# A change to a kernel

A Trainium2 kernel in raw Bass. Each change is traced through the code before it is run; then its result is given, and at the end why.

## The inputs

From the reference program:

~~~python
kernel_name = 'mk_prb_d1_jaxref_r8_3d02a6'
~~~

The reference program's inputs, by name, type and shape:

~~~text
L0_attn_x: float32 [2, 2048, 128]
L0_attn_W_in: float32 [128, 512]
L0_attn_b_in: float32 [512]
L0_attn_W_x: float32 [256, 32]
L0_attn_b_x: float32 [32]
L0_attn_W_dt: float32 [256, 256]
L0_attn_b_dt: float32 [256]
L0_attn_W_out: float32 [256, 128]
L0_attn_b_out: float32 [128]
L0_attn_A_log: float32 [256, 16]
L0_attn_D_param: float32 [256]
L0_ffn_router_w: float32 [128, 8]
L0_ffn_router_b: float32 [8]
L0_ffn_routed_w1: float32 [8, 128, 64]
L0_ffn_routed_w3: float32 [8, 128, 64]
L0_ffn_routed_w2: float32 [8, 64, 128]
L0_ffn_shared_w1: float32 [2, 128, 64]
L0_ffn_shared_w3: float32 [2, 128, 64]
L0_ffn_shared_w2: float32 [2, 64, 128]
~~~

## The kernel

This version passes the check below. Parts that the changes do not touch are left out, as marked.

~~~python
import concourse.bass as bass
from concourse import mybir
from contextlib import ExitStack
F32 = mybir.dt.float32
BF16 = mybir.dt.bfloat16
U32 = mybir.dt.uint32
ALU = mybir.AluOpType
ACT = mybir.ActivationFunctionType
EXP_LN_SET = "natural_log_exp_and_others"
P = 128
BATCH, SEQ, D = 2, 2048, 128
INNER, STATES = 256, 16
KD = INNER // P
EXPERTS, SHARED, H = 8, 2, 64
EPT = P // H
RT = EXPERTS // EPT
ET = (EXPERTS + SHARED) // EPT
CHUNK = 512
NT = CHUNK // P
CHUNKS = BATCH * SEQ // CHUNK
CPB = SEQ // CHUNK
PARTS = 3
BC = 2 * STATES
SPREAD = PARTS * (BC + EXPERTS)
EPS = 1e-5
# ... lines 26 to 46 stand in the diff
    def __add__(self, d):
        return Chunk(self.k + d, self.turn)
    def count(self, per, more):
        v = per * self.k + more
        return v if self.turn is None else self.turn * (2 * per) + v
    @property
    def index(self):
        return self.count(1, 0)
    def since(self, k):
        return self.turn is not None or self.k >= k
# ... lines 57 to 60 left out
    def real(self):
        return self.turn is not None or 0 <= self.k < CHUNKS
class Steps:
    def __init__(self):
        self.n, self.turn, self.per = 0, None, 0
    def next(self):
        self.n += 1
        return self.n if self.turn is None else self.turn * self.per + self.n
    def enter(self, turn, per):
        self.turn, self.per, self.base = turn, per, self.n
    def leave(self, turns):
        assert self.n - self.base == self.per, (self.n - self.base, self.per)
        self.n, self.turn = self.base + turns * self.per, None
def job_before(n, job):
    i = JOBS.index(job) - JOB_BANKS
    while True:
        m = n if i >= 0 else n + -1
        before = JOBS[i % len(JOBS)]
        if before == "--" or not job_lives(m, before):
            i -= JOB_BANKS
            if m.turn is None and m.k < 0:
                return None
            if i < -len(JOBS):
                return None
            continue
        return m, before
def job_lives(n, job):
    return n.turn is not None or (0 <= n.k - 2 < CHUNKS if job[0] == "O" else n.real)
def at_state(c, slot, ahead):
    return c + (slot + ahead) // STATES, (slot + ahead) % STATES
def mixed_layer_program(nc, x, W_in, b_in, W_x, b_x, W_dt, b_dt, W_out, b_out, A_log, D_param,
# ... lines 92 to 96 left out
    with ctx:
        def sb(name, shape, dt=F32):
            return ctx.enter_context(nc.sbuf_tensor(name, shape, dt))
        def pb(name, shape):
            return ctx.enter_context(nc.psum_tensor(name, shape, F32))
        def sem(name):
            return ctx.enter_context(nc.semaphore(name))
        w_in = sb("w_in", [P, 2 * INNER])
        w_x3 = sb("w_x3", [P, KD, PARTS * BC])
        w_dt = sb("w_dt", [P, KD, INNER])
        w_out = sb("w_out", [P, KD, D])
        w_r = sb("w_r", [P, EXPERTS])
        w1 = sb("w1", [P, EXPERTS + SHARED, H])
        w3 = sb("w3", [P, EXPERTS + SHARED, H])
        w2 = sb("w2", [P, ET, D])
# ... lines 112 to 114 left out
        bias_out = sb("bias_out", [P, D])
        bias_r = sb("bias_r", [P, EXPERTS])
        d_par = sb("d_par", [P, KD])
        a_log = sb("a_log", [P, KD, STATES])
        a_neg = sb("a_neg", [P, KD, STATES])
        ident = sb("ident", [P, P])
        selector = sb("selector", [SPREAD, BC + RT, P], BF16)
        rows = sb("rows", [SPREAD, BC + EXPERTS])
        part_mask = sb("part_mask", [SPREAD, 2])
# ... lines 124 to 129 stand in the diff
        x_res = sb("x_res", [P, NT, D])
        stats = sb("stats", [P, NT, 6])
# ... lines 132 to 137 stand in the diff
        top = sb("top", [P, NT, 8])
        top_at = sb("top_at", [P, NT, 8], U32)
        top_f = sb("top_f", [P, NT, 2])
# ... lines 141 to 150 stand in the diff
        hid = sb("hid", [P, 2, ET, CHUNK])
        rest = sb("rest", [SPREAD, CHUNK])
        part = sb("part", [SPREAD, CHUNK], BF16)
        parts = sb("parts", [SPREAD, 2, CHUNK], BF16)
        soft = sb("soft", [P, KD, CHUNK])
        dt = sb("dt", [P, 2, KD, CHUNK])
        dtu = sb("dtu", [P, 2, KD, CHUNK])
        yz = sb("yz", [P, KD, CHUNK])
# ... lines 159 to 172 stand in the diff
        s_first = sem("first_loads")
        s_weights = sem("weights_loaded")
        s_small = sem("small_loaded")
        s_selector = sem("selector_made")
        s_x = [sem("x_even_loaded"), sem("x_odd_loaded")]
        s_res = sem("residual_loaded")
        s_half = sem("minus_half_set")
        s_nobias = sem("gates_bias_zeroed")
        s_a = sem("a_ready")
# ... lines 182 to 194 stand in the diff
        s_A = sem("w1_done")
        s_up = sem("w1_read")
        s_silu = sem("silu_done")
        s_upsilu = sem("up_silu_done")
        s_X = sem("x_dbl_done")
# ... lines 200 to 212 left out
        s_Bps = sem("b_spread")
        s_Cps = sem("c_spread")
        s_Gps = sem("gate_spread")
        s_Bsb = sem("b_copied")
        s_Csb = sem("c_copied")
        s_bxd = sem("bx_by_dve")
        s_bxp = sem("bx_by_pool")
        s_decay = sem("decay_ready")
        s_scan = sem("scanned")
# ... lines 222 to 224 left out
        s_skip = sem("skip_added")
        s_yz = sem("yz_ready")
# ... lines 227 to 230 left out
        s_dve = sem("dve_step")
        s_act = sem("act_step")
        block = ctx.enter_context(nc.Block())
        def whole_run(eng, main, steps=None, per=0):
# ... lines 235 to 237 left out
            with eng.Fori(0, pairs) as turn:
                if steps:
                    steps.enter(turn, per)
                main(Chunk(1, turn))
                main(Chunk(2, turn))
                if steps:
                    steps.leave(pairs)
# ... lines 245 to 247 left out
        def _(sp):
            def load_x(c):
                if c.since(2):
                    sp.wait_ge(s_xn, c.count(1, -1))
                sp.dma_start(x_t[:, c.parity], x_v[c.index]).then_inc(s_x[c.parity], 16)
            def rows_in_and_out(c):
                if c.since(1):
                    sp.wait_ge(s_out, c.count(NT, 0))
                    sp.dma_start(out_v[(c + -1).index], out_sb[:]).then_inc(s_sent, 16)
                    sp.wait_ge(s_sent, c.count(16, 0))
                sp.dma_start(x_res[:], x_v[c.index]).then_inc(s_res, 16)
            load_x(Chunk(0))
            sp.dma_start(ident[:], ident_c).then_inc(s_ident, 16)
            for dst, src in [
                (w_r[:], router_w), (w_in[:], W_in), (iota[:], iota_c),
                (w1[:, 0:EXPERTS, :], routed_w1.rearrange("e d h -> d e h")),
                (w1[:, EXPERTS:, :], shared_w1.rearrange("e d h -> d e h")),
            ]:
                sp.dma_start(dst, src).then_inc(s_first, 16)
            for dst, src in [
                (rows[:], rows_c), (part_mask[:], part_mask_c),
                (w_dt[:], W_dt.rearrange("(k p) n -> p k n", p=P)),
                (w3[:, 0:EXPERTS, :], routed_w3.rearrange("e d h -> d e h")),
                (w3[:, EXPERTS:, :], shared_w3.rearrange("e d h -> d e h")),
                (keep[:], keep_c), (d_par[:], D_param),
                (bias_out[:], b_out.rearrange("(a d) -> a d", a=1).to_broadcast([P, D])),
# ... lines 274 to 276 left out
            ]:
                sp.dma_start(dst, src).then_inc(s_weights, 16)
# ... lines 279 to 287 left out
                rows_in_and_out(Chunk(k))
            sp.wait_ge(s_out, NT * CHUNKS)
            sp.dma_start(out_v[CHUNKS - 1], out_sb[:]).then_inc(s_sent, 16)
            sp.wait_ge(s_sent, 16 * CHUNKS)
        @block.gpsimd
        def _(pool):
            def inverse_deviation(n):
                pool.wait_ge(s_stats, n.count(1, 1))
# ... lines 296 to 301 stand in the diff
                                 ).then_inc(s_selector, 1)
                pool.tensor_copy(selector[:, BC:].rearrange("r j (e h) -> r (j e) h", e=EPT),
                                 rows[:, BC:].unsqueeze(2).to_broadcast([SPREAD, EXPERTS, H])).then_inc(s_selector, 1)
            def dt_times_u(n):
                pool.wait_ge(s_dt, n.count(KD, KD))
                pool.tensor_tensor(dtu[:, n.parity], dt[:, n.parity], xz[:, n.parity, 0:KD],
                                   ALU.mult).then_inc(s_dtu, 1)
            def residual_plus_bias(c):
                pool.wait_ge(s_res, c.count(16, 16))
                pool.tensor_tensor(x_res[:], x_res[:], bias_out[:].unsqueeze(1).to_broadcast([P, NT, D]),
                                   ALU.add).then_inc(s_resid, 1)
            def bx(c, s):
                k = POOL_B.index(s)
# ... lines 315 to 327 stand in the diff
                pool.wait_ge(s_scan, c.count(KD * STATES, KD * (s + 1)))
                if s >= Y_RING or c.since(1):
                    pool.wait_ge(s_sum, c.count(STATES, s + 1 - Y_RING))
                pool.tensor_tensor(hc[:, s % Y_RING], h_ring[:, :, s % H_RING],
                                   c_sb[:, s % C_RING].unsqueeze(1).to_broadcast([P, KD, CHUNK]),
                                   ALU.mult).then_inc(s_hc, 1)
            def main(c):
                for slot in range(STATES):
                    n = c + 1
# ... lines 337 to 361 stand in the diff
                act.wait_ge(s_small, 16 * N_SMALL)
                nc.scalar.activation(a_neg[:], a_log[:], ACT.Exp).then_inc(s_a, 1)
                act.wait_ge(s_a, 1)
                nc.scalar.activation(a_neg[:], a_neg[:], ACT.Copy, scale=-1.0).then_inc(s_a, 1)
            def input_projection(n, m):
                if m == 0 and n.since(2):
                    act.wait_ge(s_yz, n.count(1, -1))
                if m == 0 and n.first:
                    decay_rates()
                act.wait_ge(s_Z, n.count(2 * KD, m + 1))
                nc.scalar.activation(xz[:, n.parity, m], job_ps[BANK[f"Z{m}"]][:], ACT.Identity,
                                     bias=bias_in[:, m:m + 1]).then_inc(s_xz, 1)
            def expert_up(n, j):
                act.wait_ge(s_A, n.count(ET, j + 1))
                nc.scalar.copy(up[:, j], job_ps[BANK[f"A{j}"]][:]).then_inc(s_up, 1)
            def first_part(n):
                if n.first:
                    act.wait_ge(s_nobias, 1)
                act.wait_ge(s_X, n.count(1, 1))
                nc.scalar.activation(rest[:], job_ps[BANK["X0"]][0:SPREAD, :], ACT.Identity,
                                     bias=bias_x3[:, 0:1]).then_inc(s_xdbl, 1)
                act.wait_ge(s_xdbl, n.count(1, 1))
                nc.scalar.copy(part[:], rest[:]).then_inc(s_p1, 1)
            def second_part(n):
                act.wait_ge(s_r1, n.count(1, 1))
                nc.scalar.copy(part[:], rest[:]).then_inc(s_p2, 1)
            def softplus_begin(n, k):
                ps = job_ps[BANK[f"D{k}"]]
                act.wait_ge(s_D, n.count(KD, k + 1))
                nc.scalar.activation(soft[:, k], ps[:], ACT.Abs, bias=bias_dt[:, k:k + 1]).then_inc(s_act, 1)
                nc.scalar.activation(dt[:, n.parity, k], ps[:], ACT.Relu, bias=bias_dt[:, k:k + 1]).then_inc(s_relu, 1)
            def softplus_end(n, k):
                act.wait_ge(s_act, steps.next())
                nc.scalar.activation(soft[:, k], soft[:, k], ACT.Exp, scale=-1.0).then_inc(s_act, 1)
                act.wait_ge(s_act, steps.next())
                nc.scalar.activation(soft[:, k], soft[:, k], ACT.Ln, bias=1.0).then_inc(s_soft, 1)
            def silu_xz(n):
                act.wait_ge(s_xz, n.count(2 * KD, 2 * KD))
                nc.scalar.activation(xz[:, n.parity], xz[:, n.parity], ACT.Silu).then_inc(s_silu, 1)
                nc.scalar.preload_act_table_set(EXP_LN_SET)
            def silu_up(n):
                act.wait_ge(s_up, n.count(ET, ET))
# ... lines 404 to 420 stand in the diff
                if s >= C_RING or c.since(1):
                    act.wait_ge(s_hc, c.count(STATES, s + 1 - C_RING))
                nc.scalar.copy(c_sb[:, s % C_RING], c_ps[:]).then_inc(s_Csb, 1)
# ... lines 424 to 462 stand in the diff
                            silu_xz(n)
                        if slot == SILU_UP:
                            silu_up(n)
            small = [
                (bias_in[:], b_in),
                (bias_r[:], router_b.rearrange("(a d) -> a d", a=1).to_broadcast([P, EXPERTS])),
            ]
            small += [(w_x3[:, :, q * BC:(q + 1) * BC], W_x.rearrange("(k p) n -> p k n", p=P)) for q in range(PARTS)]
            small += [(bias_x3[q * BC:(q + 1) * BC, :], b_x.rearrange("(n a) -> n a", a=1)) for q in range(PARTS)]
            small += [(bias_dt[:], b_dt), (a_log[:], A_log.rearrange("(k p) s -> p k s", p=P))]
            assert len(small) == N_SMALL
            for dst, src in small:
                act.dma_start(dst, src).then_inc(s_small, 16)
            nc.scalar.preload_act_table_set(EXP_LN_SET)
            whole_run(act, main, steps, ACT_STEPS)
        @block.vector
# ... lines 479 to 486 stand in the diff
                loaded = 16 * (n.k // 2 + 1)
                dve.wait_ge(s_x[n.parity], loaded if n.turn is None else n.turn * 16 + loaded)
                for t in range(NT):
                    ins = V.bn_stats(stats[:, t], x_t[:, n.parity, t])
                ins.then_inc(s_dve, 1)
                dve.wait_ge(s_dve, steps.next())
                V.memset(seat[:], 0.0)
# ... lines 494 to 505 stand in the diff
                    dve.wait_ge(s_first, 16 * N_FIRST)
                dve.wait_ge(s_R, n.count(1, 1))
                V.tensor_tensor(logits[:], job_ps[BANK["R0"]][:, 0:NT * EXPERTS].rearrange("p (t e) -> p t e", t=NT),
                                every_tile(bias_r[:]), ALU.add).then_inc(s_logits, 1)
                dve.wait_ge(s_logits, n.count(1, 1))
                V.memset(seat[:], 0.0)
                for t in range(NT):
                    ins = V.max(top[:, t], logits[:, t])
                ins.then_inc(s_dve, 1)
# ... lines 515 to 539 stand in the diff
                dve.wait_ge(s_p1, n.count(1, 1))
                V.scalar_tensor_tensor(rest[:], part[:], part_mask[:, 0:1], rest[:], ALU.mult, ALU.add).then_inc(s_r1, 1)
            def take_part_2(n):
                dve.wait_ge(s_p2, n.count(1, 1))
                V.scalar_tensor_tensor(parts[:, n.parity], part[:], part_mask[:, 1:2], rest[:],
                                       ALU.mult, ALU.add).then_inc(s_parts, 1)
            def softplus_sum(n, k):
                dve.wait_ge(s_soft, n.count(KD, k + 1))
                V.tensor_tensor(dt[:, n.parity, k], dt[:, n.parity, k], soft[:, k], ALU.add).then_inc(s_dt, 1)
            def hidden(n, j):
# ... lines 550 to 552 left out
                V.tensor_tensor(hid[:, n.parity, j], job_ps[BANK[f"M{j}"]][:], up[:, j], ALU.mult).then_inc(s_hid, 1)
            def gated(n, j):
                dve.wait_ge(s_Gps, n.count(RT, j + 1))
                dve.wait_ge(s_hid, n.count(ET, j + 1))
                V.tensor_tensor(hid[:, n.parity, j], job_ps[BANK[f"G{j}"]][:], hid[:, n.parity, j],
                                ALU.mult).then_inc(s_gated, 1)
            def bx(c, s):
                k = DVE_B.index(s)
# ... lines 561 to 579 stand in the diff
                    dve.wait_ge(s_carry, c.count(STATES // H_RING, 1 + extra))
                if s >= H_RING or c.since(1):
# ... lines 582 to 588 stand in the diff
                following = (c + 1).index
# ... lines 590 to 613 stand in the diff
                    take_part_2(n)
                for job, k in [(job, int(job[1])) for job in JOBS if SLOT.get(job) == slot - 1]:
                    if job[0] == "M":
                        hidden(n, k)
                    if job[0] == "G":
                        gated(n, k)
                for k in range(KD):
# ... lines 621 to 649 stand in the diff
        @block.tensor
        def _(pe):
            mm = nc.tensor.matmul
            def bank_for(n, job):
                found = job_before(n, job)
                if found:
                    m, before = found
                    kind, j = before[0], int(before[1])
                    if kind == "T":
# ... lines 659 to 661 left out
                    elif kind == "Z":
                        pe.wait_ge(s_xz, m.count(2 * KD, j + 1))
                    elif kind == "A":
# ... lines 665 to 667 left out
                    elif kind == "X":
                        pe.wait_ge(s_xdbl, m.count(1, 1))
                    elif kind == "D":
# ... lines 671 to 675 left out
                return job_ps[BANK[job]]
            def project_out(c, t, ps):
                if t == 0:
                    pe.wait_ge(s_gated, c.count(RT, RT))
                    pe.wait_ge(s_hid, c.count(ET, ET))
                    pe.wait_ge(s_yz, c.count(1, 1))
                tile = slice(t * P, (t + 1) * P)
                for j in range(ET):
                    mm(ps[:, 0:D], hid[:, c.parity, j, tile], w2[:, j], start=(j == 0), stop=False)
                for k in range(KD):
                    ins = mm(ps[:, 0:D], yz[:, k, tile], w_out[:, k], start=False, stop=(k == KD - 1))
                ins.then_inc(s_O, 1)
            def front_job(n, job):
                ps = bank_for(n, job)
                u = xz[:, n.parity]
                kind, j = job[0], int(job[1])
                if kind == "T" and n.first:
# ... lines 693 to 695 left out
                if kind == "X" and n.first:
                    pe.wait_ge(s_small, 16 * N_SMALL)
                if kind == "D" and n.first:
# ... lines 699 to 701 left out
                if kind == "T":
                    pe.wait_ge(s_xn, n.count(1, 1))
                    for t in range(NT):
                        ins = nc.tensor.transpose(ps[:, t * P:(t + 1) * P], xn[:, t], ident[:])
                    ins.then_inc(s_T, 1)
                if kind == "R":
                    pe.wait_ge(s_xnT, n.count(1, 1))
                    for t in range(NT):
                        ins = mm(ps[:, t * EXPERTS:(t + 1) * EXPERTS], xn_t[:, t * P:(t + 1) * P], w_r[:],
                                 start=True, stop=True)
                    ins.then_inc(s_R, 1)
                if kind == "Z":
                    mm(ps[:], w_in[:, j * P:(j + 1) * P], xn_t[:], start=True, stop=True).then_inc(s_Z, 1)
                if kind == "A":
                    mm(ps[:], w1[:, EPT * j:EPT * (j + 1)], xn_t[:], start=True, stop=True).then_inc(s_A, 1)
                if kind == "O":
                    project_out(n + -2, j, ps)
                if kind == "X":
                    pe.wait_ge(s_silu, n.count(1, 1))
                    pe.wait_ge(s_gates, n.count(1, 1))
                    for k in range(KD):
                        mm(ps[0:PARTS * BC, :], w_x3[:, k], u[:, k], start=(k == 0), stop=(k == KD - 1))
                    for t in range(NT):
                        ins = mm(ps[PARTS * BC:SPREAD, t * P:(t + 1) * P],
                                 gates3[:, t].rearrange("p q e -> p (q e)"), ident[:], start=True, stop=True)
                    ins.then_inc(s_X, 1)
                if kind == "D":
                    for k in range(KD):
                        ins = mm(ps[:], w_dt[:, k, j * P:(j + 1) * P], u[:, k], start=(k == 0), stop=(k == KD - 1))
                    ins.then_inc(s_D, 1)
                if kind == "M":
                    mm(ps[:], w3[:, EPT * j:EPT * (j + 1)], xn_t[:], start=True, stop=True).then_inc(s_M, 1)
                if kind == "G":
                    pe.wait_ge(s_parts, n.count(1, 1))
                    mm(ps[:], selector[:, BC + j], parts[:, n.parity], start=True, stop=True).then_inc(s_Gps, 1)
# ... lines 737 to 749 stand in the diff
                mm(c_ps[:], selector[:, STATES + s], parts[:, c.parity], start=True, stop=True).then_inc(s_Cps, 1)
# ... lines 751 to 757 stand in the diff
            def jobs(n, slot):
                for job in JOBS:
                    if SLOT.get(job) == slot and job_lives(n, job):
# ... lines 761 to 779 stand in the diff
        "L0_ffn_routed_w1", "L0_ffn_routed_w3", "L0_ffn_routed_w2", "L0_ffn_shared_w1", "L0_ffn_shared_w3",
        "L0_ffn_shared_w2"]
def _constants(np):
    rows = np.zeros((SPREAD, BC + EXPERTS), np.float32)
    mask = np.zeros((SPREAD, 2), np.float32)
    for q in range(PARTS):
        for i in range(BC):
            rows[q * BC + i, i] = 1
        for e in range(EXPERTS):
            rows[PARTS * BC + q * EXPERTS + e, BC + e] = 1
        for r in (slice(q * BC, (q + 1) * BC), slice(PARTS * BC + q * EXPERTS, PARTS * BC + (q + 1) * EXPERTS)):
# ... lines 791 to 796 left out
    iota = np.tile(np.arange(EXPERTS, dtype=np.float32), (P, 1))
    return [("ident", np.eye(P, dtype=np.float32)), ("rows", rows), ("part_mask", mask), ("iota", iota),
            ("keep", keep)]
def kernel(**inputs):
# ... lines 801 to 806 left out
    for n in ("L0_attn_b_in", "L0_attn_b_dt", "L0_attn_D_param"):
        data[n] = data[n].reshape(-1, P).T
# ... lines 809 to 812 left out
    args.append(nc.dram_tensor("out_dram", (BATCH, SEQ, D), F32, kind="ExternalOutput").ap())
# ... lines 814 to 816 left out
~~~

## The check

Each version is built for the chip and then run in the instruction-level simulator with its race detector on. The run must end, and the outputs must be finite and agree with the reference within bounds. A version can fail by a data race, a semaphore race, a deadlock, NaN or inf, wrong values, a read of memory that it has not written, or a refusal by the build. The simulator fills memory that was never written with NaN and refuses most reads of bytes that still belong to an earlier tile.

## Change 1, to the kernel above

~~~diff
--- before.py
+++ after.py
@@ -26,21 +26,22 @@
 BIG = 3.4028234e38
 POOL_B = [s for s in range(STATES) if s % 2 == 1]
 DVE_B = [s for s in range(STATES) if s not in POOL_B]
-C_RING, Y_RING, BX_RING, H_RING, DECAY_RING = 4, 4, 2, 8, 4
-assert len(POOL_B) % BX_RING == 0 and len(DVE_B) % BX_RING == 0
+C_RING, Y_RING, B_RING, BX_DVE_RING, BX_POOL_RING, H_RING = 4, 4, 2, 2, 4, 8
+assert len(POOL_B) % BX_POOL_RING == 0 and len(DVE_B) % BX_DVE_RING == 0
 N_FIRST, N_WEIGHTS, N_SMALL = 5, 11, 4 + 2 * PARTS
-ACT_STEPS, DVE_STEPS = 2 * 4, 2 * 6
-SLOT = {"T0": 2, "R0": 3, "Z0": 3, "Z1": 4, "Z2": 4, "Z3": 5, "A0": 5, "O0": 6, "A1": 6, "X0": 7, "A2": 7,
-        "D0": 8, "A3": 8, "D1": 9, "A4": 9, "O1": 9, "O2": 10, "O3": 10, "M0": 11, "G0": 12, "M1": 12,
-        "G1": 13, "M2": 13, "G2": 14, "M3": 14, "G3": 15, "M4": 15}
+ACT_STEPS, DVE_STEPS = 2 * 4, 2 * 2
+SLOT = {"T0": 3, "R0": 4, "Z0": 5, "Z1": 5, "Z2": 6, "Z3": 6, "A0": 7, "A1": 7, "D0": 8, "D1": 9,
+        "A2": 10, "O0": 10, "X0": 11, "A3": 12, "O1": 12, "A4": 13, "O2": 13, "O3": 14, "M0": 15,
+        "M1": 16, "G0": 16, "M2": 17, "G1": 17, "M3": 18, "G2": 18, "M4": 19, "G3": 19}
 JOBS = list(SLOT)
-JOB_BANKS, B_BANKS = 3, 2
+JOB_BANKS = 2
 while len(JOBS) % JOB_BANKS:
     JOBS.append("--")
 BANK = {job: i % JOB_BANKS for i, job in enumerate(JOBS)}
-SPREAD_B, COPY_B, SPREAD_C, COPY_C, DECAY, BX, TIMES_C, SUM = 3, 3, 2, 2, 2, 2, -1, -2
-STATS, RSTD, NORM, SKIP, FINISH_Y, TOP2, RATIO, GATES = 0, 0, 1, 2, 3, 4, 5, 6
-SILU_XZ, REST_1, PART_2, REST_2, DTU, SILU_UP, RESIDUAL = 6, 9, 10, 11, 12, 10, 4
+SPREAD_B, COPY_B, BX, DECAY, SCAN, SPREAD_C, COPY_C, TIMES_C, SUM = 0, -1, -1, -3, -4, -4, -5, -6, -7
+STATS, RSTD, NORM, FINISH_Y = 0, 0, 2, 7
+TOP2, DIFF, RATIO, TOTAL, GATES = 5, 5, 7, 8, 8
+SILU_XZ, DTU, PART_1, REST_1, PART_2, REST_2, SILU_UP, RESIDUAL = 7, 12, 12, 13, 14, 15, 14, 9
 class Chunk:
     def __init__(self, k, turn=None):
         self.k, self.turn, self.parity = k, turn, k % 2
@@ -124,6 +125,7 @@
         iota = sb("iota", [P, EXPERTS])
         keep = sb("keep", [P, 2, CHUNKS])
         minus_half = sb("minus_half", [P, NT])
+        minus_one = sb("minus_one", [P, NT])
         eps = sb("eps", [P, NT])
         seat = sb("seat", [P, 1])
         x_t = sb("x_t", [P, 2, NT, D])
@@ -132,6 +134,8 @@
         mean_var = sb("mean_var", [P, NT, 2])
         var_eps = sb("var_eps", [P, NT])
         rstd = sb("rstd", [P, NT])
+        minus_mean = sb("minus_mean", [P, NT])
+        shift = sb("shift", [P, NT])
         xn = sb("xn", [P, NT, D])
         xn_t = sb("xn_t", [P, CHUNK])
         logits = sb("logits", [P, NT, EXPERTS])
@@ -141,10 +145,8 @@
         diff = sb("diff", [P, NT])
         ratio = sb("ratio", [P, NT])
         total = sb("total", [P, NT])
-        gate_1 = sb("gate_1", [P, NT])
-        gate_2 = sb("gate_2", [P, NT])
-        pick_1 = sb("pick_1", [P, NT, EXPERTS])
-        pick_2 = sb("pick_2", [P, NT, EXPERTS])
+        gate = sb("gate", [P, NT, 2])
+        pick = sb("pick", [P, NT, 2, EXPERTS])
         gates3 = sb("gates3", [P, NT, PARTS, EXPERTS])
         xz = sb("xz", [P, 2, 2 * KD, CHUNK])
         up = sb("up", [P, ET, CHUNK])
@@ -159,14 +161,14 @@
         out_sb = sb("out_sb", [P, NT, D])
         carry = sb("carry", [P, KD, STATES])
         h_ring = sb("h_ring", [P, KD, H_RING, CHUNK])
-        decay_ring = sb("decay_ring", [P, KD, DECAY_RING, CHUNK])
-        bx_dve = sb("bx_dve", [P, BX_RING, KD, CHUNK])
-        bx_pool = sb("bx_pool", [P, BX_RING, KD, CHUNK])
-        b_sb = sb("b_sb", [P, BX_RING, CHUNK])
+        bx_dve = sb("bx_dve", [P, BX_DVE_RING, KD, CHUNK])
+        bx_pool = sb("bx_pool", [P, BX_POOL_RING, KD, CHUNK])
+        b_sb = sb("b_sb", [P, B_RING, CHUNK])
         c_sb = sb("c_sb", [P, C_RING, CHUNK])
         hc = sb("hc", [P, Y_RING, KD, CHUNK])
         y_ps = pb("y_ps", [P, KD, CHUNK])
-        b_ps = [pb(f"b_ps{i}", [P, CHUNK]) for i in range(B_BANKS)]
+        decay_ps = pb("decay_ps", [P, KD, CHUNK])
+        b_ps = pb("b_ps", [P, CHUNK])
         c_ps = pb("c_ps", [P, CHUNK])
         job_ps = [pb(f"job_ps{i}", [P, CHUNK]) for i in range(JOB_BANKS)]
         s_ident = sem("identity_loaded")
@@ -182,13 +184,19 @@
         s_stats = sem("stats_ready")
         s_vareps = sem("var_eps_ready")
         s_rstd = sem("rstd_ready")
+        s_shift = sem("shift_ready")
         s_xn = sem("xn_ready")
         s_T = sem("transposed")
         s_xnT = sem("xn_t_ready")
         s_R = sem("logits_done")
         s_logits = sem("logits_read")
         s_diff = sem("diff_ready")
+        s_top = sem("top_two_found")
         s_ratio = sem("ratio_ready")
+        s_total = sem("total_ready")
+        s_gate1 = sem("gate_1_ready")
+        s_gate2 = sem("gate_2_ready")
+        s_pick = sem("picks_weighted")
         s_gates = sem("gates_ready")
         s_Z = sem("in_proj_done")
         s_xz = sem("in_proj_read")
@@ -296,6 +304,24 @@
                 pool.tensor_tensor(var_eps[:], mean_var[:, :, 1], eps[:], ALU.add).then_inc(s_vareps, 1)
                 pool.wait_ge(s_vareps, n.count(1, 1))
                 pool.tensor_tensor(rstd[:], var_eps[:], minus_half[:], ALU.pow).then_inc(s_rstd, 1)
+                pool.tensor_tensor(minus_mean[:], mean_var[:, :, 0], minus_one[:], ALU.mult)
+                pool.wait_ge(s_rstd, n.count(1, 1))
+                pool.tensor_tensor(shift[:], minus_mean[:], rstd[:], ALU.mult).then_inc(s_shift, 1)
+            def wide(ap):
+                return ap.unsqueeze(3).to_broadcast([P, NT, 2, EXPERTS])
+            def second_less_first(n):
+                pool.wait_ge(s_top, n.count(1, 1))
+                pool.tensor_tensor(diff[:], top[:, :, 1], top[:, :, 0], ALU.subtract).then_inc(s_diff, 1)
+                pool.tensor_copy(top_f[:], top_at[:, :, 0:2]).then_inc(s_diff, 1)
+            def gates(n):
+                pool.wait_ge(s_gate1, n.count(1, 1))
+                pool.tensor_tensor(gate[:, :, 1], ratio[:], gate[:, :, 0], ALU.mult).then_inc(s_gate2, 1)
+                pool.wait_ge(s_gate2, n.count(1, 1))
+                pool.tensor_tensor(pick[:], pick[:], wide(gate[:]), ALU.mult).then_inc(s_pick, 1)
+                pool.wait_ge(s_pick, n.count(1, 1))
+                for q in range(PARTS):
+                    ins = pool.tensor_tensor(gates3[:, :, q], pick[:, :, 0], pick[:, :, 1], ALU.add)
+                ins.then_inc(s_gates, 1)
             def make_selectors():
                 pool.wait_ge(s_weights, 16 * N_WEIGHTS)
                 pool.tensor_copy(selector[:, 0:BC], rows[:, 0:BC].unsqueeze(2).to_broadcast([SPREAD, BC, P])
@@ -315,13 +341,13 @@
                 if k == 0:
                     pool.wait_ge(s_dtu, c.count(1, 1))
                 pool.wait_ge(s_Bsb, c.count(len(POOL_B), k + 1))
-                before = POOL_B[k - BX_RING]
-                if k >= BX_RING:
+                before = POOL_B[k - BX_POOL_RING]
+                if k >= BX_POOL_RING:
                     pool.wait_ge(s_scan, c.count(KD * STATES, KD * (before + 1)))
                 elif c.since(1):
                     pool.wait_ge(s_scan, c.count(KD * STATES, KD * (before + 1 - STATES)))
-                pool.tensor_tensor(bx_pool[:, k % BX_RING], dtu[:, c.parity],
-                                   b_sb[:, k % BX_RING].unsqueeze(1).to_broadcast([P, KD, CHUNK]),
+                pool.tensor_tensor(bx_pool[:, k % BX_POOL_RING], dtu[:, c.parity],
+                                   b_sb[:, k % B_RING].unsqueeze(1).to_broadcast([P, KD, CHUNK]),
                                    ALU.mult).then_inc(s_bxp, 1)
             def h_times_c(c, s):
                 pool.wait_ge(s_Csb, c.count(STATES, s + 1))
@@ -337,25 +363,36 @@
                     d, s = at_state(c, slot, BX)
                     if d.real and s in POOL_B:
                         bx(d, s)
-                    d, s = at_state(c, slot, TIMES_C)
-                    if d.real:
-                        h_times_c(d, s)
                     if slot == RSTD and n.real:
                         inverse_deviation(n)
                         if n.first:
                             make_selectors()
+                    if slot == DIFF and n.real:
+                        second_less_first(n)
+                    if slot == GATES and n.real:
+                        gates(n)
                     if slot == DTU and n.real:
                         dt_times_u(n)
+                    d, s = at_state(c, slot, TIMES_C)
+                    if d.real:
+                        h_times_c(d, s)
                     if slot == RESIDUAL and (c + -1).real:
                         residual_plus_bias(c + -1)
             pool.memset(minus_half[:], -0.5).then_inc(s_half, 1)
             pool.memset(eps[:], EPS).then_inc(s_half, 1)
-            pool.wait_ge(s_half, 2)
+            pool.memset(minus_one[:], -1.0).then_inc(s_half, 1)
+            pool.wait_ge(s_half, 3)
             whole_run(pool, main)
         @block.scalar
         def _(act):
             steps = Steps()
-            def normalised_rows(n):
+            def normalise(n):
+                act.wait_ge(s_shift, n.count(1, 1))
+                for t in range(NT):
+                    ins = nc.scalar.activation(xn[:, t], x_t[:, n.parity, t], ACT.Identity,
+                                               scale=rstd[:, t:t + 1], bias=shift[:, t:t + 1])
+                ins.then_inc(s_xn, 1)
+            def transposed_rows(n):
                 act.wait_ge(s_T, n.count(1, 1))
                 nc.scalar.copy(xn_t[:], job_ps[BANK["T0"]][:]).then_inc(s_xnT, 1)
             def decay_rates():
@@ -404,17 +441,19 @@
                 nc.scalar.activation(up[:], up[:], ACT.Silu).then_inc(s_upsilu, 1)
                 nc.scalar.preload_act_table_set(EXP_LN_SET)
             def gate_ratio(n):
-                act.wait_ge(s_diff, n.count(1, 1))
+                act.wait_ge(s_diff, n.count(2, 2))
                 nc.scalar.activation(ratio[:], diff[:], ACT.Exp).then_inc(s_ratio, 1)
+                act.wait_ge(s_ratio, n.count(1, 1))
+                nc.scalar.activation(total[:], ratio[:], ACT.Identity, bias=1.0).then_inc(s_total, 1)
             def decay(c, s):
                 if s == 0 and c.first:
                     act.wait_ge(s_a, 2)
                 for k in range(KD):
                     if s == 0:
                         act.wait_ge(s_dt, c.count(KD, k + 1))
-                    if s >= DECAY_RING or c.since(1):
-                        act.wait_ge(s_scan, c.count(KD * STATES, KD * (s - DECAY_RING) + k + 1))
-                    nc.scalar.activation(decay_ring[:, k, s % DECAY_RING], dt[:, c.parity, k], ACT.Exp,
+                    if s > 0 or c.since(1):
+                        act.wait_ge(s_scan, c.count(KD * STATES, KD * (s - 1) + k + 1))
+                    nc.scalar.activation(decay_ps[:, k], dt[:, c.parity, k], ACT.Exp,
                                          scale=a_neg[:, k, s:s + 1]).then_inc(s_decay, 1)
             def copy_c(c, s):
                 act.wait_ge(s_Cps, c.count(STATES, s + 1))
@@ -424,39 +463,43 @@
             def copy_b(c, s):
                 k = POOL_B.index(s)
                 act.wait_ge(s_Bps, c.count(STATES, s + 1))
-                if k >= BX_RING or c.since(1):
-                    act.wait_ge(s_bxp, c.count(len(POOL_B), k + 1 - BX_RING))
-                nc.scalar.copy(b_sb[:, k % BX_RING], b_ps[s % B_BANKS][:]).then_inc(s_Bsb, 1)
+                if k >= B_RING or c.since(1):
+                    act.wait_ge(s_bxp, c.count(len(POOL_B), k + 1 - B_RING))
+                nc.scalar.copy(b_sb[:, k % B_RING], b_ps[:]).then_inc(s_Bsb, 1)
+            def evacuate(n, slot):
+                for job in JOBS:
+                    k = int(job[1]) if job in SLOT else None
+                    if SLOT.get(job) != slot - 1:
+                        continue
+                    if job[0] == "T":
+                        transposed_rows(n)
+                    if job[0] == "Z":
+                        input_projection(n, k)
+                    if job[0] == "A":
+                        expert_up(n, k)
+                    if job[0] == "X":
+                        first_part(n)
+                    if job[0] == "D":
+                        softplus_begin(n, k)
+                        softplus_end(n, k)
             def main(c):
+                n = c + 1
                 for slot in range(STATES):
-                    n = c + 1
-                    if n.real:
-                        for job, k in [(job, int(job[1])) for job in JOBS if SLOT.get(job) == slot - 1]:
-                            if job[0] == "T":
-                                normalised_rows(n)
-                            if job[0] == "Z":
-                                input_projection(n, k)
-                            if job[0] == "A":
-                                expert_up(n, k)
-                            if job[0] == "X":
-                                first_part(n)
-                            if job[0] == "D":
-                                softplus_begin(n, k)
-                        if slot == RATIO:
-                            gate_ratio(n)
+                    d, s = at_state(c, slot, COPY_B)
+                    if d.real and s in POOL_B:
+                        copy_b(d, s)
+                    d, s = at_state(c, slot, COPY_C)
+                    if d.real:
+                        copy_c(d, s)
                     d, s = at_state(c, slot, DECAY)
                     if d.real:
                         decay(d, s)
-                    d, s = at_state(c, slot, COPY_C)
-                    if d.real:
-                        copy_c(d, s)
-                    d, s = at_state(c, slot, COPY_B)
-                    if d.real and s in POOL_B:
-                        copy_b(d, s)
                     if n.real:
-                        for k in range(KD):
-                            if slot == SLOT[f"D{k}"] + 1:
-                                softplus_end(n, k)
+                        evacuate(n, slot)
+                        if slot == NORM:
+                            normalise(n)
+                        if slot == RATIO:
+                            gate_ratio(n)
                         if slot == PART_2:
                             second_part(n)
                         if slot == SILU_XZ:
@@ -479,8 +522,6 @@
         def _(dve):
             V = nc.vector
             steps = Steps()
-            def wide(ap):
-                return ap.unsqueeze(2).to_broadcast([P, NT, EXPERTS])
             def every_tile(ap):
                 return ap.unsqueeze(1).to_broadcast([P, NT, EXPERTS])
             def norm_stats(n):
@@ -494,12 +535,6 @@
                 for t in range(NT):
                     ins = V.bn_aggr(mean_var[:, t], stats[:, t])
                 ins.then_inc(s_stats, 1)
-            def norm_apply(n):
-                dve.wait_ge(s_rstd, n.count(1, 1))
-                for t in range(NT):
-                    ins = V.tensor_scalar(xn[:, t], x_t[:, n.parity, t], mean_var[:, t, 0:1], rstd[:, t:t + 1],
-                                          ALU.subtract, ALU.mult)
-                ins.then_inc(s_xn, 1)
             def route_top(n):
                 if n.first:
                     dve.wait_ge(s_small, 16 * N_SMALL)
@@ -515,25 +550,13 @@
                 dve.wait_ge(s_dve, steps.next())
                 V.memset(seat[:], 0.0)
                 for t in range(NT):
-                    V.max_index(top_at[:, t], top[:, t], logits[:, t])
-                V.tensor_tensor(diff[:], top[:, :, 1], top[:, :, 0], ALU.subtract).then_inc(s_diff, 1)
-            def route_gates(n):
-                dve.wait_ge(s_ratio, n.count(1, 1))
-                V.tensor_copy(top_f[:], top_at[:, :, 0:2])
-                V.tensor_scalar(total[:], ratio[:], 1.0, None, ALU.add).then_inc(s_dve, 1)
-                dve.wait_ge(s_dve, steps.next())
-                V.reciprocal(gate_1[:], total[:]).then_inc(s_dve, 1)
-                V.tensor_tensor(pick_1[:], every_tile(iota[:]), wide(top_f[:, :, 0]), ALU.is_equal)
-                V.tensor_tensor(pick_2[:], every_tile(iota[:]), wide(top_f[:, :, 1]), ALU.is_equal)
-                dve.wait_ge(s_dve, steps.next())
-                V.tensor_tensor(gate_2[:], ratio[:], gate_1[:], ALU.mult).then_inc(s_dve, 1)
-                dve.wait_ge(s_dve, steps.next())
-                V.tensor_tensor(pick_1[:], pick_1[:], wide(gate_1[:]), ALU.mult)
-                V.tensor_tensor(pick_2[:], pick_2[:], wide(gate_2[:]), ALU.mult).then_inc(s_dve, 1)
-                dve.wait_ge(s_dve, steps.next())
-                for q in range(PARTS):
-                    ins = V.tensor_tensor(gates3[:, :, q], pick_1[:], pick_2[:], ALU.add)
-                ins.then_inc(s_gates, 1)
+                    ins = V.max_index(top_at[:, t], top[:, t], logits[:, t])
+                ins.then_inc(s_top, 1)
+            def first_gate(n):
+                dve.wait_ge(s_total, n.count(1, 1))
+                V.tensor_tensor(pick[:], iota[:].unsqueeze(1).unsqueeze(1).to_broadcast([P, NT, 2, EXPERTS]),
+                                top_f[:].unsqueeze(3).to_broadcast([P, NT, 2, EXPERTS]), ALU.is_equal)
+                V.reciprocal(gate[:, :, 0], total[:]).then_inc(s_gate1, 1)
             def take_part_1(n):
                 if n.first:
                     dve.wait_ge(s_weights, 16 * N_WEIGHTS)
@@ -561,19 +584,19 @@
                 if k == 0:
                     dve.wait_ge(s_dtu, c.count(1, 1))
                 dve.wait_ge(s_Bps, c.count(STATES, s + 1))
-                before = DVE_B[k - BX_RING]
-                if k >= BX_RING:
+                before = DVE_B[k - BX_DVE_RING]
+                if k >= BX_DVE_RING:
                     dve.wait_ge(s_scan, c.count(KD * STATES, KD * (before + 1)))
                 elif c.since(1):
                     dve.wait_ge(s_scan, c.count(KD * STATES, KD * (before + 1 - STATES)))
-                V.tensor_tensor(bx_dve[:, k % BX_RING], b_ps[s % B_BANKS][:].unsqueeze(1).to_broadcast([P, KD, CHUNK]),
+                V.tensor_tensor(bx_dve[:, k % BX_DVE_RING], b_ps[:].unsqueeze(1).to_broadcast([P, KD, CHUNK]),
                                 dtu[:, c.parity], ALU.mult).then_inc(s_bxd, 1)
             def scan(c, s):
                 if s in POOL_B:
-                    k, src = POOL_B.index(s), bx_pool
+                    k, src, ring = POOL_B.index(s), bx_pool, BX_POOL_RING
                     dve.wait_ge(s_bxp, c.count(len(POOL_B), k + 1))
                 else:
-                    k, src = DVE_B.index(s), bx_dve
+                    k, src, ring = DVE_B.index(s), bx_dve, BX_DVE_RING
                     dve.wait_ge(s_bxd, c.count(len(DVE_B), k + 1))
                 if s % H_RING == 0:
                     extra = 0 if c.turn is None and c.k == CHUNKS - 1 else s // H_RING
@@ -582,7 +605,7 @@
                     dve.wait_ge(s_hc, c.count(STATES, s + 1 - H_RING))
                 for d in range(KD):
                     dve.wait_ge(s_decay, c.count(KD * STATES, KD * s + d + 1))
-                    V.tensor_tensor_scan(h_ring[:, d, s % H_RING], decay_ring[:, d, s % DECAY_RING], src[:, k % BX_RING, d],
+                    V.tensor_tensor_scan(h_ring[:, d, s % H_RING], decay_ps[:, d], src[:, k % ring, d],
                                          carry[:, d, s:s + 1], ALU.mult, ALU.add).then_inc(s_scan, 1)
             def keep_carry(c, s):
                 dve.wait_ge(s_scan, c.count(KD * STATES, KD * (s + 1)))
@@ -590,24 +613,25 @@
                 V.tensor_scalar(carry[:, :, s + 1 - H_RING:s + 1], h_ring[:, :, :, CHUNK - 1],
                                 keep[:, 0, bass.ds(following, 1)], keep[:, 1, bass.ds(following, 1)],
                                 ALU.max, ALU.min).then_inc(s_carry, 1)
-            def add_skip(c):
+            def finish_y(c):
                 dve.wait_ge(s_sum, c.count(STATES, STATES))
                 for k in range(KD):
-                    V.scalar_tensor_tensor(yz[:, k], xz[:, c.parity, k], d_par[:, k:k + 1], y_ps[:, k],
+                    V.scalar_tensor_tensor(y_ps[:, k], xz[:, c.parity, k], d_par[:, k:k + 1], y_ps[:, k],
                                            ALU.mult, ALU.add).then_inc(s_skip, 1)
-            def finish_y(c):
                 dve.wait_ge(s_skip, c.count(KD, KD))
-                V.tensor_tensor(yz[:], yz[:], xz[:, c.parity, KD:], ALU.mult).then_inc(s_yz, 1)
+                V.tensor_tensor(yz[:], y_ps[:], xz[:, c.parity, KD:], ALU.mult).then_inc(s_yz, 1)
             def add_residual(c, t):
                 dve.wait_ge(s_O, c.count(NT, t + 1))
                 if t == 0:
                     dve.wait_ge(s_resid, c.count(1, 1))
                 V.tensor_tensor(out_sb[:, t], job_ps[BANK[f"O{t}"]][:, 0:D], x_res[:, t], ALU.add).then_inc(s_out, 1)
             def front(n, slot):
+                if slot == STATS:
+                    norm_stats(n)
                 if slot == TOP2:
                     route_top(n)
-                if slot == GATES:
-                    route_gates(n)
+                if slot == TOTAL:
+                    first_gate(n)
                 if slot == REST_1:
                     take_part_1(n)
                 if slot == REST_2:
@@ -621,29 +645,25 @@
                     if slot == SLOT[f"D{k}"] + 2:
                         softplus_sum(n, k)
             def main(c):
+                n = c + 1
                 for slot in range(STATES):
-                    n = c + 1
-                    if slot == STATS and n.real:
-                        norm_stats(n)
+                    d, s = at_state(c, slot, SCAN)
+                    if d.real:
+                        scan(d, s)
+                        if (s + 1) % H_RING == 0 and (d + 1).real:
+                            keep_carry(d, s)
                     d, s = at_state(c, slot, BX)
                     if d.real and s in DVE_B:
                         bx(d, s)
                     if c.real:
-                        scan(c, slot)
-                        if (slot + 1) % H_RING == 0 and n.real:
-                            keep_carry(c, slot)
                         front(c, slot + STATES)
-                    if slot == NORM and n.real:
-                        norm_apply(n)
-                    if slot == SKIP and (c + -1).real:
-                        add_skip(c + -1)
+                    if n.real:
+                        front(n, slot)
                     if slot == FINISH_Y and (c + -1).real:
                         finish_y(c + -1)
                     for t in range(NT):
                         if slot == SLOT[f"O{t}"] + 1 and (c + -1).real:
                             add_residual(c + -1, t)
-                    if n.real:
-                        front(n, slot)
             V.memset(bias_x3[PARTS * BC:SPREAD, :], 0.0).then_inc(s_nobias, 1)
             V.memset(carry[:], 0.0).then_inc(s_carry, 1)
             whole_run(dve, main, steps, DVE_STEPS)
@@ -737,13 +757,13 @@
             def spread_b(c, s):
                 if s == 0:
                     pe.wait_ge(s_parts, c.count(1, 1))
-                if s >= B_BANKS or c.since(1):
-                    before, chunks = (s - B_BANKS) % STATES, 0 if s >= B_BANKS else -1
+                if s > 0 or c.since(1):
+                    before, chunks = (s - 1) % STATES, 0 if s else -1
                     if before in POOL_B:
                         pe.wait_ge(s_Bsb, (c + chunks).count(len(POOL_B), POOL_B.index(before) + 1))
                     else:
                         pe.wait_ge(s_bxd, (c + chunks).count(len(DVE_B), DVE_B.index(before) + 1))
-                mm(b_ps[s % B_BANKS][:], selector[:, s], parts[:, c.parity], start=True, stop=True).then_inc(s_Bps, 1)
+                mm(b_ps[:], selector[:, s], parts[:, c.parity], start=True, stop=True).then_inc(s_Bps, 1)
             def spread_c(c, s):
                 if s > 0 or c.since(1):
                     pe.wait_ge(s_Csb, c.count(STATES, s))
@@ -751,7 +771,7 @@
             def sum_states(c, s):
                 pe.wait_ge(s_hc, c.count(STATES, s + 1))
                 if s == 0 and c.since(1):
-                    pe.wait_ge(s_skip, c.count(KD, 0))
+                    pe.wait_ge(s_yz, c.count(1, 0))
                 for d in range(KD):
                     ins = mm(y_ps[:, d], ident[:], hc[:, s % Y_RING, d], start=(s == 0), stop=(s == STATES - 1))
                 ins.then_inc(s_sum, 1)
@@ -761,19 +781,19 @@
                         front_job(n, job)
             def main(c):
                 for slot in range(STATES):
-                    d, s = at_state(c, slot, SPREAD_B)
-                    if d.real:
-                        spread_b(d, s)
-                    d, s = at_state(c, slot, SPREAD_C)
-                    if d.real:
-                        spread_c(d, s)
                     d, s = at_state(c, slot, SUM)
-                    if slot == SKIP:
-                        jobs(c + 1, slot)
-                    if d.real:
+                    if d.real and s > 0:
                         sum_states(d, s)
-                    if slot != SKIP:
-                        jobs(c + 1, slot)
+                    e, i = at_state(c, slot, SPREAD_C)
+                    if e.real:
+                        spread_c(e, i)
+                    e, i = at_state(c, slot, SPREAD_B)
+                    if e.real:
+                        spread_b(e, i)
+                    jobs(c, slot + STATES)
+                    jobs(c + 1, slot)
+                    if d.real and s == 0:
+                        sum_states(d, s)
             whole_run(pe, main)
 _INS = ["L0_attn_x", "L0_attn_W_in", "L0_attn_b_in", "L0_attn_W_x", "L0_attn_b_x", "L0_attn_W_dt", "L0_attn_b_dt",
         "L0_attn_W_out", "L0_attn_b_out", "L0_attn_A_log", "L0_attn_D_param", "L0_ffn_router_w", "L0_ffn_router_b",
~~~

### Trace

1. Hunks in order.
 - Constants: `decay_ring` goes, `BX_POOL_RING` is 4, `JOB_BANKS` is 2, `DVE_STEPS` is 4, and SLOT and all offsets are new.
 - Buffers: new `minus_one`, `minus_mean`, `shift`, `gate`, `pick`, and PSUM `decay_ps`; one `b_ps`.
 - Semaphores: new s_shift, s_top, s_total, s_gate1, s_gate2, s_pick.
 - Pool: `minus_mean` and `shift`, `second_less_first`, `gates`, a four-deep `bx_pool`.
 - Scalar: `normalise`, `total`, decay into PSUM, `evacuate`, new order.
 - Vector: `first_gate`, in-place `finish_y`, front over slots 16 to 20.
 - Tensor: one `b_ps`, the `s_yz` wait, new order, jobs past slot 15.

2. Space. PSUM: y_ps 2 banks, decay_ps 2, b_ps 1, c_ps 1, job_ps 2, which is 8 of 8. SBUF loses `decay_ring` (2*4*512*4 = 16384 bytes per partition) and gains two bx_pool slots (8192). It fits.

3. Step counters. Each softplus pair (begin, end) raises s_act twice and calls `steps.next()` twice; two k and two chunks per turn give 8 = ACT_STEPS. Vector has one step in `norm_stats` and one in `route_top`, over two chunks 4 = DVE_STEPS. Both agree.

4. Job banks. 27 jobs plus one "--" make 28. Is any bank's predecessor evacuated too late? Z0 (index 2) follows T0, A0 follows Z2, D0 follows A0, X0 follows A2, O1 follows X0, G0 follows M0: each reader runs by the slot in which the writer waits. T0 (index 0) follows G3 of the previous chunk, issued in the same PE slot 3, with its evacuation in DVE slot 4. Before that, DVE slot 4 needs decay state 0 (ACT slot 3) and Bps only up to state 3, which PE issues before T0. No cycle. Some wait lines of `bank_for` are left out.

5. D0 and D1 now precede X0, which carried `pe.wait_ge(s_silu, n.count(1, 1))`. The printed D matmuls carry no such wait. Do they read xz before Silu? D0's bank predecessor is A0, whose evacuation ACT issues in slot 8, after `silu_xz` in slot 7. The Trainium skill states that ScalarE's queue is strict FIFO, so A0's s_up increment follows Silu. The exact wait for kind "A" is left out, but a wait on that evacuation closes this.

6. xz reuse. `input_projection` for m 0 runs in ACT slot 6 and waits `s_yz` for chunk n-2, whose `finish_y` is in DVE slot 7. DVE slot 7 needs decay state 3 (ACT slot 6, placed before `evacuate`), Bps state 6 (PE slot 6, before its jobs) and s_sum for the last state (start of PE slot 6). All come before the blocked instruction, so no deadlock.

7. State pipeline at a middle slot t. PE spreads B state t after state t-1 is consumed by ACT or DVE in slot t. DVE scans t-4 using decay t-4 from ACT slot t-1. ACT's decay t-3 waits `KD * (s - 1) + k + 1`, scan t-4; for s = 0 that is 32c + k - 1, which is state 15, half k of the previous chunk. Pool's TIMES_C uses scan t-6, PE sums t-7. `bx_pool` with k >= 4 waits on the scan of `POOL_B[k - 4]`. Each wait points at earlier work.

8. PSUM operands. The scan has one PSUM input (`decay_ps`), `finish_y` has one (`y_ps`), bx has one (`b_ps`). decay_ps k 0 and k 1 are separate banks, so ACT filling one while DVE reads the other does not collide. The next chunk's first sum waits `s_yz`, which follows both reads of y_ps.

9. Routing chain. s_top, s_diff (2), s_ratio, s_total, s_gate1, s_gate2, s_pick, s_gates run in line. `pick` has no increment of its own, but the following reciprocal on the same engine raises s_gate1. `gates` waits before each read of a Pool product. `iota` is covered by DVE's earlier s_first wait.

10. The Pool chain of `inverse_deviation`. The order is:
 - `pool.tensor_tensor(rstd[:], ...).then_inc(s_rstd, 1)`
 - `pool.tensor_tensor(minus_mean[:], mean_var[:, :, 0], minus_one[:], ALU.mult)`, with no increment
 - `pool.wait_ge(s_rstd, n.count(1, 1))`
 - `pool.tensor_tensor(shift[:], minus_mean[:], rstd[:], ALU.mult)`

 For n = 0 the wait asks for s_rstd >= 1, which the rstd instruction meets alone. It was issued before `minus_mean`, so its completion says nothing of minus_mean's. `shift` reads all of minus_mean right after its writer.

11. Could something else order that pair? No later increment precedes the read. The skill says that completion gates only what waits on an instruction's semaphore and does not hold back the next Pool instruction. Its measured stale read is for a different core's partitions; here each core reads its own 16, so silicon may well give right values. That is a reservation about the chip, not an ordering by semaphore. The neighbouring read-after-writes on Pool are each guarded: var_eps by s_vareps, the memsets by `pool.wait_ge(s_half, 3)`, gate by s_gate2, pick by s_pick. Only minus_mean lacks a guard, and it occurs at every chunk, first at slot 0 of the first main.

12. Reuse of rstd and shift by the next chunk. Pool's `second_less_first(n)` waits s_top, which follows R0, T0 and s_xn of chunk n, before `inverse_deviation(n + 1)`. That reuse is ordered, and the same chain orders mean_var.

13. Weighing. Slots, counters, banks and PSUM operands hold in the printed lines. The one unguarded pair is minus_mean to shift, met in the first chunk's prologue. A race detector that orders accesses by semaphores is expected to report it; if it trusts Pool's own program order within a core, the version would pass. The forecast is a data race on `minus_mean`.

Verdict before the run: it fails with a data race (chance of passing: 22 in 100).

### Result

The version failed with a data race.

~~~text
RaceCondition: Single-core race (core 0)
READ(minus_mean) without proper synchronization with prior op WRITE(minus_mean) which is Pool instruction #11, but this READ is only synchronized with Pool instructions through #10.
Prior Instruction I-162 :  PL TensorTensor out=[dt.float32@minus_mean_set:[[4, 128], [1, 4]]] in=[dt.float32@mean_var_set:[[8, 128], [2, 4]], dt.float32@minus_one_set:[[4, 128], [1, 4]]] op=AluOpType.mult 
Current Instruction I-164 :  PL TensorTensor wait:S[rstd_ready]>=1 out=[dt.float32@shift_set:[[4, 128], [1, 4]]] in=[dt.float32@minus_mean_set:[[4, 128], [1, 4]], dt.float32@rstd_set:[[4, 128], [1, 4]]] op=AluOpType.mult  update:S[shift_ready]++1
~~~

## Trying a fix

Step 10 found this: `minus_mean` is I-162, Pool #11; `shift` is I-164, whose `rstd_ready` >= 1 covers Pool only through #10, the `rstd` product. The repair can put #11 under a counted increment; issuing it before `rstd` does so and leaves every count unchanged.

~~~diff
--- before.py
+++ after.py
@@ -304,6 +304,6 @@
                 pool.tensor_tensor(var_eps[:], mean_var[:, :, 1], eps[:], ALU.add).then_inc(s_vareps, 1)
                 pool.wait_ge(s_vareps, n.count(1, 1))
+                pool.tensor_tensor(minus_mean[:], mean_var[:, :, 0], minus_one[:], ALU.mult)
                 pool.tensor_tensor(rstd[:], var_eps[:], minus_half[:], ALU.pow).then_inc(s_rstd, 1)
-                pool.tensor_tensor(minus_mean[:], mean_var[:, :, 0], minus_one[:], ALU.mult)
                 pool.wait_ge(s_rstd, n.count(1, 1))
                 pool.tensor_tensor(shift[:], minus_mean[:], rstd[:], ALU.mult).then_inc(s_shift, 1)
~~~

The increment of `s_rstd` now comes from the instruction after `minus_mean`, so the wait before `shift` covers both products. The inputs of `minus_mean` are already guarded by `s_stats` and `s_half`, and no count or buffer changes. The risk is a second fault hidden by this early race, in the new slots or in a left-out bank wait. The printed chains look ordered, so passing is likelier than not. Chance of passing: 80 in 100.

The patched version passed the check.

The run confirms that the printed order now satisfies the checker and that no second fault showed; it was not run on a chip. The patch cures the ordering without a new wait or count. It moves `minus_mean` ahead of `rstd`. Giving `minus_mean` its own increment and `shift` a wait on it would keep the order that the change wrote.

## Why change 1 failed

Under this checker, a same-engine read on Pool needs an explicit drain or a wait that covers an increment raised by the writer or a later compute instruction of that engine, directly or through other engines' waits. The original kernel has no `minus_mean`.

On a chip (not run), the Trainium skill's hazard needs a different core's partitions. Both operands span the same 128, and each core finishes its share before starting the next instruction, so by that page only the checker objects.

The trace in hindsight. The forecast of a data race on `minus_mean` was right, and step 10 decided it.

One detail of step 1 is false: not all slots and offsets are new. `D0` and `D1` stay at 8 and 9, `STATS` and `RSTD` at 0 and `DTU` at 12. Nothing later rests on it. Recounted, these hold: 8 and 4 steps per turn (step 3), 27 jobs plus one filler (step 4), 8 PSUM banks, 16384 bytes lost and 8192 gained (step 2), and 32c + k - 1 for the decay wait (step 7).

Steps 4 and 5 rested partly on left-out `bank_for` lines, as they say. Step 13's "prologue" rested on left-out lines of `whole_run`.

The result settles step 13's doubt: the checker does not trust Pool's program order. Step 11's reservation about silicon stays not run. The trace named no second fault, and the patched version passed without one showing.

To carry over. When an instruction without an increment is added between a producer and a wait on that producer's semaphore, check whether some wait before the read covers an increment of that instruction or of a later compute instruction on the same engine, directly or through other engines' waits, or whether an explicit drain of that engine stands between the write and the read. Under this checker an increment issued earlier does not cover its write, even for a reader on the same engine.
